# A change to a kernel

A Trainium2 kernel in raw Bass. Each change is traced through the code before it is run; then its result is given, and at the end why.

## The inputs

The reference program's inputs, by name, type and shape:

~~~text
L0_attn_x: float32 [16, 256, 128]
L0_attn_in_proj_w: float32 [512, 128]
L0_attn_conv_w: float32 [256, 1, 4]
L0_attn_conv_b: float32 [256]
L0_attn_x_proj_w: float32 [40, 256]
L0_attn_dt_proj_w: float32 [256, 8]
L0_attn_dt_proj_b: float32 [256]
L0_attn_A_log: float32 [256, 16]
L0_attn_D: float32 [256]
L0_attn_out_proj_w: float32 [128, 256]
L0_attn_ln1_g: float32 [128]
L0_attn_ln1_b: float32 [128]
L0_attn_ln2_g: float32 [128]
L0_attn_ln2_b: float32 [128]
L0_attn_ffn_w1: float32 [512, 128]
L0_attn_ffn_b1: float32 [512]
L0_attn_ffn_w2: float32 [128, 512]
L0_attn_ffn_b2: float32 [128]
L0_ffn_Wg: float32 [8, 128, 512]
L0_ffn_Wu: float32 [8, 128, 512]
L0_ffn_Wd: float32 [8, 512, 128]
~~~

## The kernel

This version passes the check below.

~~~python
from contextlib import ExitStack
import concourse.bass as bass
from concourse import mybir
F32 = mybir.dt.float32
F32R = mybir.dt.float32r
ALU = mybir.AluOpType
ACT = mybir.ActivationFunctionType
P = 128
EPS = 1e-5
DMA = 16
PACK = {}
_at = 0
for _name, _n in (("g1", 1), ("b1", 1), ("g2", 1), ("b2", 1), ("conv_w", 8), ("conv_b", 2),
                  ("dt_b", 2), ("D", 2), ("ffn_b1", 4), ("A_log", 32)):
    PACK[_name] = (_at, _at + _n)
    _at += _n
PACKED = _at
def build(nc, x, packed, win, xproj, dtproj, wout, w1, w2, ffn_b2, wg, wu, wd, out):
    B, L, DM = x.shape
    NE, _, FF = wg.shape
    NS = 16
    TOK = 512
    NCH = B * L // TOK
    NJ = TOK // P
    NB = TOK // L
    DI = win.shape[1] // 2
    NT = DI // P
    TAPS = 4
    FT = FF // P
    UNITS = NE * FT
    FFT = w1.shape[1] // P
    SLOTS = UNITS
    SWITCH = 20
    DA_RING, W_RING, GU_RING, SG_RING, HM_RING = 8, 2, 2, 2, 8
    BURST = 4
    POOL_ADDS = (1, 3, 5, 7, 9, 11, 13)
    BURST_AT = (4, 12, 20, 28)
    assert SLOTS == 2 * NS and DM == P and DA_RING == 2 * BURST
    BC = 2 * NS
    DTR = dtproj.shape[0]
    DT0 = 2 * BC
    XP = DT0 + DTR
    x_view = x.rearrange("(c b) (h p) d -> c p (b h) d", b=NB, p=P)
    out_view = out.rearrange("(c b) (h p) d -> c p (b h) d", b=NB, p=P)
    with ExitStack() as ctx:
        def sb(name, shape, dt=F32):
            return ctx.enter_context(nc.sbuf_tensor(name, shape, dt))
        def ps(name, shape):
            return ctx.enter_context(nc.psum_tensor(name, shape, F32))
        def sem(name):
            return ctx.enter_context(nc.semaphore(name))
        par = sb("par", [P, PACKED])
        a_neg = sb("a_neg", [P, NT, NS])
        win_sb = sb("win_sb", [P, 2 * DI])
        xproj_sb = sb("xproj_sb", [P, NT, XP])
        dtproj_sb = sb("dtproj_sb", [XP, DI])
        wout_sb = sb("wout_sb", [P, NT, DM])
        w1_sb = sb("w1_sb", [P, FFT * P])
        w2_sb = sb("w2_sb", [P, FFT, DM])
        b2_rows = sb("b2_rows", [P, DM])
        wg_hi = sb("wg_hi", [P, NE, FF], F32R)
        wg_lo = sb("wg_lo", [P, NE, FF], F32R)
        wu_hi = sb("wu_hi", [P, NE, FF], F32R)
        wu_lo = sb("wu_lo", [P, NE, FF], F32R)
        wd_sb = sb("wd_sb", [P, NE, FT, DM])
        ident = sb("ident", [P, P])
        ident_r = sb("ident_r", [P, P], F32R)
        pick = sb("pick", [2 * BC, BC])
        pick_r = sb("pick_r", [2 * BC, BC], F32R)
        minus_half = sb("minus_half", [P, NJ])
        one = sb("one", [P, 1])
        xf = sb("xf", [P, NJ, DM])
        xn1_hT = sb("xn1_hT", [P, TOK])
        xn1 = xn1_hT[:, :].rearrange("p (j d) -> p j d", d=DM)
        hT = xn1_hT
        xnT = sb("xnT", [P, TOK])
        xi = sb("xi", [P, NT, NB, L + TAPS - 1])
        xc = sb("xc", [P, NT, TOK])
        bcdt = sb("bcdt", [XP, TOK])
        sp_relu = sb("sp_relu", [P, NT, TOK])
        sz = sb("sz", [P, NT, TOK])
        bc = sb("bc", [2 * BC, TOK], F32R)
        bc_late = sb("bc_late", [2 * BC, TOK], F32R)
        dt = sb("dt", [P, NT, TOK])
        u = sb("u", [P, NT, TOK])
        b_rep = sb("b_rep", [P, 2, TOK])
        dA = sb("dA", [P, DA_RING, NT, NB, L])
        w = sb("w", [P, W_RING, NT, TOK])
        h = sb("h", [P, NT, TOK])
        y = sb("y", [P, NT, TOK])
        xb = sb("xb", [P, NJ, DM])
        x1 = sb("x1", [P, NJ, DM])
        xn2 = sb("xn2", [P, NJ, DM])
        fh = sb("fh", [P, FFT, TOK])
        sp_exp = fh[:, 0:NT, :]
        sp_log = fh[:, NT:2 * NT, :]
        y2 = fh[:, 0:NT, :]
        x_hi = sb("x_hi", [P, TOK], F32R)
        x_lo = sb("x_lo", [P, TOK], F32R)
        sg = sb("sg", [P, SG_RING, TOK])
        hm = sb("hm", [P, HM_RING, TOK])
        yT = xn2[:, :, :].rearrange("p j d -> p (j d)")
        w_stage = hm[:, :, :].rearrange("p (r e) f -> p r e f", e=2)
        res = sb("res", [P, NJ, DM])
        stats = sb("stats", [P, 4, NJ, 6])
        mv = sb("mv", [P, 4, NJ, 2])
        ve = sb("ve", [P, 4, NJ])
        rstd = sb("rstd", [P, 4, NJ])
        ps_g = ps("ps_g", [P, GU_RING, TOK])
        ps_u = ps("ps_u", [P, GU_RING, TOK])
        ps_y = ps("ps_y", [P, TOK])
        ps_b = ps("ps_b", [P, TOK])
        ps_c = ps("ps_c", [P, TOK])
        ps_m = ps("ps_m", [P, TOK])
        def col(name, k=0):
            return par[:, PACK[name][0] + k:PACK[name][0] + k + 1]
        par_loaded, small_loaded, wd_loaded = sem("par_loaded"), sem("small_loaded"), sem("wd_loaded")
        stage_loaded = [sem(f"stage_loaded{r}") for r in range(HM_RING // 2)]
        stage_hi, stage_lo = sem("stage_hi"), sem("stage_lo")
        ident_steps, consts_made, halves_made, a_exp, a_made = sem("ident_steps"), sem("consts_made"), sem("halves_made"), sem("a_exp"), sem("a_made")
        ring_zeroed, pads_zeroed = sem("ring_zeroed"), sem("pads_zeroed")
        xf_loaded, xb_loaded, stored = sem("xf_loaded"), sem("xb_loaded"), sem("stored")
        ln_steps = [sem(f"ln_steps{k}") for k in range(4)]
        ln_var = [sem(f"ln_var{k}") for k in range(4)]
        ln_rstd = [sem(f"ln_rstd{k}") for k in range(4)]
        ln_done = [sem(f"ln_done{k}") for k in range(4)]
        aggr_held = sem("aggr_held")
        m_full, m_free = sem("m_full"), sem("m_free")
        xi_ready = sem("xi_ready")
        conv_taps = sem("conv_taps")
        xc_ready = sem("xc_ready")
        sp_abs = sem("sp_abs")
        sp_exps = sem("sp_exps")
        sp_logs = sem("sp_logs")
        sp_rest = sem("sp_rest")
        sp_round = sem("sp_round")
        dt_ready, u_ready = sem("dt_ready"), sem("u_ready")
        bc_hi, bc_lo, bc_kept = sem("bc_hi"), sem("bc_lo"), sem("bc_kept")
        b_spread, c_spread, b_copied = sem("b_spread"), sem("c_spread"), sem("b_copied")
        dA_ready, w_ready = sem("dA_ready"), sem("w_ready")
        scanned, read_out, y_added = sem("scanned"), sem("read_out"), sem("y_added")
        y_begun = sem("y_begun")
        y2_ready = sem("y2_ready")
        x1_ready = sem("x1_ready")
        x_hi_ready = sem("x_hi_ready")
        gu_full, silu_ready, hm_ready, down_done = (
            sem("gu_full"), sem("silu_ready"), sem("hm_ready"), sem("down_done"))
        yT_ready = sem("yT_ready")
        def wait(eng, s, value):
            if not (isinstance(value, int) and value <= 0):
                eng.wait_ge(s, value)
        def has(i, off):
            return not isinstance(i, int) or 0 <= i + off < NCH
        M_USES = [(0, "z0", 0), (1, "z1", 0), (2, "turn1", 1), (3, "out_proj", -1), (4, "xi0", 1),
                  (7, "xi1", 1), (8, "turn2", -1), (9, "ffn1_0", -1), (10, "ffn1_1", -1), (11, "ffn1_2", -1),
                  (12, "ffn1_3", -1), (15, "ffn2", -1), (16, "x_proj", 1), (17, "dt0", 1), (18, "dt1", 1),
                  (19, "turn3", -1), (24, "turn4", -2)]
        LOOP0, LOOP1 = 2, NCH - 2
        def m_count(i, name):
            if not isinstance(i, int):
                return m_count(LOOP0, name) + (i - LOOP0) * len(M_USES)
            before = sum(has(j, off) for j in range(-1, i) for _, _, off in M_USES)
            names = [n for _, n, off in M_USES if has(i, off)]
            return before + names.index(name) + 1
        def add_to_y(eng, tt, i, n):
            g = i * NS + n
            eng.wait_ge(read_out, g + 1)
            if n == 0:
                eng.wait_ge(y_begun, 2 * (i + 1))
            wait(eng, y_added, g)
            tt(y[:, :, :], y[:, :, :], w[:, n % W_RING, :, :], ALU.add).then_inc(y_added, 1)
        ITER = list(range(-1, NCH + 2))
        def pipeline(eng, body):
            for i in ITER:
                if i < LOOP0 or i >= LOOP1:
                    body(i)
                elif i == LOOP0:
                    with eng.Fori(LOOP0, LOOP1) as r:
                        body(r)
        N_STAGE = 2 * NE // 2
        STAGE_RING = HM_RING // 2
        def stage_piece(i, k):
            at = {(0, 3 * p + 1): p for p in range(N_STAGE)}
            return at.get((i, k)) if isinstance(i, int) else None
        def unit_at(k):
            return (-2, UNITS - SWITCH + k) if k < SWITCH else (-1, k - SWITCH)
        def down_slot(j):
            burst = min(b for b in BURST_AT + (BURST_AT[0] + SLOTS,) if b > j)
            return burst + 2 if burst - j <= 3 else burst if burst - j <= 5 else j + 6
        block = ctx.enter_context(nc.Block())
        @block.sync
        def _(sp):
            sp.dma_start(xf[:, :, :], x_view[0, :, :, :]).then_inc(xf_loaded, DMA)
            sp.dma_start(par[:, :], packed).then_inc(par_loaded, DMA)
            sp.dma_start(win_sb[:, :], win).then_inc(small_loaded, DMA)
            sp.dma_start(xproj_sb[:, :, :], xproj.rearrange("(k p) n -> p k n", p=P)).then_inc(small_loaded, DMA)
            sp.dma_start(dtproj_sb[DT0:XP, :], dtproj).then_inc(small_loaded, DMA)
            sp.dma_start(wout_sb[:, :, :], wout.rearrange("(k p) n -> p k n", p=P)).then_inc(small_loaded, DMA)
            sp.dma_start(w1_sb[:, :], w1).then_inc(small_loaded, DMA)
            sp.dma_start(w2_sb[:, :, :], w2.rearrange("(k p) n -> p k n", p=P)).then_inc(small_loaded, DMA)
            sp.dma_start(b2_rows[:, :], ffn_b2).then_inc(small_loaded, DMA)
            def load_piece(s):
                src = (wg, wu)[s // (NE // 2)]
                e = 2 * (s % (NE // 2))
                wait(sp, stage_lo, s - STAGE_RING + 1)
                sp.dma_start(w_stage[:, s % STAGE_RING, :, :], src[e:e + 2, :, :].rearrange("e p f -> p e f")).then_inc(stage_loaded[s % STAGE_RING], DMA)
            for s in range(STAGE_RING):
                load_piece(s)
            sp.wait_ge(ln_done[0], 1)
            sp.dma_start(xf[:, :, :], x_view[1, :, :, :]).then_inc(xf_loaded, DMA)
            sp.dma_start(wd_sb[:, :, :, :], wd.rearrange("e (k p) d -> p e k d", p=P)).then_inc(wd_loaded, DMA)
            def body(i):
                if has(i, -1):
                    wait(sp, x1_ready, 3 * (i - 1))
                    sp.dma_start(xb[:, :, :], x_view[bass.ds(i - 1, 1), :, :, :].rearrange("c p j d -> p (c j) d")).then_inc(xb_loaded, DMA)
                if has(i, -2):
                    sp.wait_ge(m_free, m_count(i, "turn4"))
                    sp.dma_start(out_view[bass.ds(i - 2, 1), :, :, :].rearrange("c p j d -> p (c j) d"), res[:, :, :]).then_inc(stored, DMA)
                if has(i, 3):
                    wait(sp, ln_done[0], i + 3)
                    sp.dma_start(xf[:, :, :], x_view[bass.ds(i + 3, 1), :, :, :].rearrange("c p j d -> p (c j) d")).then_inc(xf_loaded, DMA)
            for i in ITER:
                if i < LOOP0 or i >= LOOP1 - 1:
                    body(i)
                    if i == -1:
                        for s in range(STAGE_RING, N_STAGE):
                            load_piece(s)
                elif i == LOOP0:
                    with sp.Fori(LOOP0, LOOP1 - 1) as r:
                        body(r)
            sp.wait_ge(stored, DMA * NCH)
        @block.tensor
        def _(pe):
            mm = nc.tensor.matmul
            def m_begin(i, name):
                wait(pe, m_free, m_count(i, name) - 1)
            def turn(dst, src):
                for j in range(NJ):
                    last = nc.tensor.transpose(dst[:, j * P:(j + 1) * P], src[:, j * P:(j + 1) * P], ident[:, :])
                return last
            def spread_b(c, n):
                if n == 0:
                    wait(pe, bc_lo, c + 1)
                wait(pe, b_copied, c * NS + n)
                mm(ps_b[:, :], pick_r[:, n:n + 1].to_broadcast([2 * BC, P]), bc[:, :],
                   start=True, stop=True).then_inc(b_spread, 1)
            def spread_c(c, n):
                if n == 0:
                    wait(pe, bc_kept, c + 1)
                wait(pe, read_out, c * NS + n)
                mm(ps_c[:, :], pick_r[:, NS + n:NS + n + 1].to_broadcast([2 * BC, P]), bc_late[:, :],
                   start=True, stop=True).then_inc(c_spread, 1)
            def up(c, k):
                e, f = divmod(k, FT)
                r = k % GU_RING
                g = c * UNITS + k
                if k == 0:
                    wait(pe, m_free, m_count(c + 1, "turn3"))
                if isinstance(c, int) and c == 0 and f == 0 and e % 2 == 0:
                    pe.wait_ge(stage_lo, N_STAGE)
                wait(pe, hm_ready, g - GU_RING + 1)
                for bank, hi, lo in ((ps_g, wg_hi, wg_lo), (ps_u, wu_hi, wu_lo)):
                    cols = slice(f * P, (f + 1) * P)
                    mm(bank[:, r, :], hi[:, e, cols], x_hi[:, :], start=True, stop=False)
                    mm(bank[:, r, :], hi[:, e, cols], x_lo[:, :], start=False, stop=False)
                    last = mm(bank[:, r, :], lo[:, e, cols], x_hi[:, :], start=False, stop=True)
                last.then_inc(gu_full, 1)
            def down(c, k):
                e, f = divmod(k, FT)
                if k == 0:
                    wait(pe, yT_ready, c)
                    if isinstance(c, int) and c == 0:
                        pe.wait_ge(wd_loaded, DMA)
                    mm(ps_y[:, :], ident_r[:, :], x_hi[:, :], start=True, stop=False)
                    mm(ps_y[:, :], ident_r[:, :], x_lo[:, :], start=False, stop=False)
                wait(pe, hm_ready, c * UNITS + k + 1)
                mm(ps_y[:, :], wd_sb[:, e, f, :], hm[:, k % HM_RING, :], start=False,
                   stop=(k == UNITS - 1)).then_inc(down_done, 1)
            def misc(i, name):
                m_begin(i, name)
                if name in ("z0", "z1"):
                    t = int(name[1])
                    mm(ps_m[:, :], win_sb[:, DI + t * P:DI + (t + 1) * P], xnT[:, :],
                       start=True, stop=True).then_inc(m_full, 1)
                elif name in ("xi0", "xi1"):
                    if name == "xi0":
                        wait(pe, m_free, m_count(i, "turn1"))
                    t = int(name[2])
                    mm(ps_m[:, :], win_sb[:, t * P:(t + 1) * P], xnT[:, :],
                       start=True, stop=True).then_inc(m_full, 1)
                elif name == "turn1":
                    wait(pe, ln_done[0], i + 2)
                    turn(ps_m, xn1[:, :, :].rearrange("p j d -> p (j d)")).then_inc(m_full, 1)
                elif name == "x_proj":
                    wait(pe, xc_ready, 2 * (i + 2))
                    for t in range(NT):
                        last = mm(ps_m[0:XP, :], xproj_sb[:, t, :], xc[:, t, :], start=(t == 0), stop=(t == NT - 1))
                    last.then_inc(m_full, 1)
                elif name in ("dt0", "dt1"):
                    t = int(name[2])
                    wait(pe, m_free, m_count(i, "x_proj"))
                    mm(ps_m[:, :], dtproj_sb[DT0:XP, t * P:(t + 1) * P], bcdt[DT0:XP, :],
                       start=True, stop=True).then_inc(m_full, 1)
                elif name == "out_proj":
                    wait(pe, y2_ready, i)
                    for j in range(NJ):
                        for t in range(NT):
                            last = mm(ps_m[:, j * P:(j + 1) * P], y2[:, t, j * P:(j + 1) * P], wout_sb[:, t, :],
                                      start=(t == 0), stop=(t == NT - 1))
                    last.then_inc(m_full, 1)
                elif name in ("turn2", "turn3"):
                    k = int(name[4]) - 1
                    wait(pe, ln_done[k], i)
                    turn(ps_m, xn2[:, :, :].rearrange("p j d -> p (j d)")).then_inc(m_full, 1)
                elif name.startswith("ffn1_"):
                    t = int(name[5])
                    wait(pe, m_free, m_count(i, "turn2"))
                    mm(ps_m[:, :], w1_sb[:, t * P:(t + 1) * P], hT[:, :], start=True, stop=True).then_inc(m_full, 1)
                elif name == "ffn2":
                    wait(pe, m_free, m_count(i, "ffn1_3"))
                    for j in range(NJ):
                        for t in range(FFT):
                            last = mm(ps_m[:, j * P:(j + 1) * P], fh[:, t, j * P:(j + 1) * P], w2_sb[:, t, :],
                                      start=(t == 0), stop=(t == FFT - 1))
                    last.then_inc(m_full, 1)
                elif name == "turn4":
                    wait(pe, yT_ready, i - 1)
                    turn(ps_m, yT).then_inc(m_full, 1)
            def body(i):
                for k in range(SLOTS):
                    for j in range(k - SLOTS, k):
                        if j + SLOTS > 0 and (down_slot(j) if j >= 0 else down_slot(j + SLOTS) - SLOTS) == k:
                            off, unit = unit_at(j) if j >= 0 else (-2, j + SLOTS - SWITCH)
                            if has(i, off):
                                down(i + off, unit)
                    if k % 2 == 0:
                        c, n = (0, k // 2 + 1) if k < SLOTS - 2 else (1, 0)
                        if has(i, c):
                            spread_b(i + c, n)
                    elif has(i, 0):
                        spread_c(i, k // 2)
                    off, unit = unit_at(k)
                    if has(i, off):
                        up(i + off, unit)
                    for slot, name, off in M_USES:
                        if slot == k and has(i, off):
                            misc(i, name)
            pe.wait_ge(consts_made, 3)
            pe.wait_ge(small_loaded, 7 * DMA)
            pipeline(pe, body)
        @block.scalar
        def _(act):
            fn = nc.scalar.activation
            def m_wait(i, name):
                act.wait_ge(m_full, m_count(i, name))
            def exps(c, n):
                g = c * NS + n
                wait(act, scanned, g - DA_RING + 1)
                for t in range(NT):
                    last = fn(dA[:, n % DA_RING, t, :, 1:L],
                              dt[:, t, :].rearrange("p (b l) -> p b l", b=NB)[:, :, 1:L],
                              ACT.Exp, scale=a_neg[:, t, n:n + 1])
                last.then_inc(dA_ready, 1)
            def burst(i, q):
                c, n0 = (i, (q + 1) * BURST) if q < 3 else (i + 1, 0)
                if q == 3:
                    wait(act, dt_ready, i + 2)
                for n in range(n0, n0 + BURST):
                    exps(c, n)
            def softplus_exp(i):
                act.wait_ge(sp_abs, 2 * (i + 2))
                fn(sp_exp, sp_exp, ACT.Exp, scale=-1.0).then_inc(sp_exps, 1)
            def softplus_log(i):
                act.wait_ge(sp_exps, i + 2)
                fn(sp_log, sp_exp, ACT.Ln, bias=1.0).then_inc(sp_logs, 1)
            def silu(c, k):
                g = c * UNITS + k
                act.wait_ge(gu_full, g + 1)
                wait(act, hm_ready, g - SG_RING + 1)
                fn(sg[:, k % SG_RING, :], ps_g[:, k % GU_RING, :], ACT.Silu).then_inc(silu_ready, 1)
            def copy_b(c, n):
                g = c * NS + n
                act.wait_ge(b_spread, g + 1)
                wait(act, w_ready, g - 1)
                fn(b_rep[:, n % 2, :], ps_b[:, :], ACT.Copy).then_inc(b_copied, 1)
            def begin_y(i):
                wait(act, y2_ready, i)
                for t in range(NT):
                    fn(y[:, t, :], xc[:, t, :], ACT.Copy, scale=col("D", t)).then_inc(y_begun, 1)
            def misc(i, name):
                m_wait(i, name)
                if name in ("z0", "z1"):
                    t = int(name[1])
                    wait(act, y2_ready, i)
                    fn(sz[:, t, :], ps_m[:, :], ACT.Silu).then_inc(m_free, 1)
                elif name == "turn1":
                    fn(xnT[:, :], ps_m[:, :], ACT.Identity, scale=col("g1"), bias=col("b1")).then_inc(m_free, 1)
                elif name in ("xi0", "xi1"):
                    t = int(name[2])
                    wait(act, sp_rest, 2 * (i + 1))
                    wait(act, u_ready, i + 1)
                    v = ps_m[:, :].rearrange("p (b l) -> p b l", b=NB)
                    fn(xi[:, t, :, TAPS - 1:], v, ACT.Copy).then_inc(xi_ready, 1)
                    fn(xc[:, t, :].rearrange("p (b l) -> p b l", b=NB), v, ACT.Copy,
                       scale=col("conv_w", TAPS * t + TAPS - 1)).then_inc(m_free, 1)
                elif name == "x_proj":
                    wait(act, bc_lo, i + 1)
                    fn(bcdt[:, :], ps_m[0:XP, :], ACT.Copy).then_inc(m_free, 1)
                elif name in ("dt0", "dt1"):
                    t = int(name[2])
                    if t == 0:
                        wait(act, dt_ready, i + 1)
                        if has(i, -1):
                            wait(act, m_full, m_count(i, "ffn2"))
                    fn(sp_exp[:, t, :], ps_m[:, :], ACT.Abs, bias=col("dt_b", t)).then_inc(sp_abs, 1)
                    fn(sp_relu[:, t, :], ps_m[:, :], ACT.Relu, bias=col("dt_b", t)).then_inc(m_free, 1)
                elif name == "turn2":
                    fn(hT[:, :], ps_m[:, :], ACT.Identity, scale=col("g2"), bias=col("b2")).then_inc(m_free, 1)
                elif name.startswith("ffn1_"):
                    t = int(name[5])
                    if t == 0 and has(i, 0):
                        wait(act, dt_ready, i + 1)
                    fn(fh[:, t, :], ps_m[:, :], ACT.Relu, bias=col("ffn_b1", t)).then_inc(m_free, 1)
                elif name == "turn3":
                    wait(act, gu_full, UNITS * (i - 1))
                    fn(x_hi[:, :], ps_m[:, :], ACT.Copy).then_inc(x_hi_ready, 1)
            def split_hi(s):
                dst = (wg_hi, wu_hi)[s // (NE // 2)]
                e = 2 * (s % (NE // 2))
                act.wait_ge(stage_loaded[s % STAGE_RING], DMA * (s // STAGE_RING + 1))
                fn(dst[:, e:e + 2, :], w_stage[:, s % STAGE_RING, :, :], ACT.Copy).then_inc(stage_hi, 1)
            def conv_silu(i, t):
                act.wait_ge(conv_taps, (TAPS - 1) * (2 * (i + 1) + t + 1))
                fn(xc[:, t, :], xc[:, t, :], ACT.Silu, bias=col("conv_b", t)).then_inc(xc_ready, 1)
            def body(i):
                for k in range(SLOTS):
                    if k % 2 == 0:
                        c, n = (0, k // 2 + 1) if k < SLOTS - 2 else (1, 0)
                        if has(i, c):
                            copy_b(i + c, n)
                    if k == 1 and has(i, 0):
                        begin_y(i)
                    if k in BURST_AT:
                        q = BURST_AT.index(k)
                        if has(i, 0 if q < 3 else 1):
                            burst(i, q)
                        if q == 2 and has(i, 1):
                            softplus_exp(i)
                    if k == 23 and has(i, -2):
                        act.wait_ge(down_done, UNITS * (i - 1))
                        fn(yT, ps_y[:, :], ACT.Copy).then_inc(yT_ready, 1)
                    off, unit = unit_at(k)
                    if has(i, off):
                        silu(i + off, unit)
                    for slot, name, off in M_USES:
                        if slot == k and has(i, off) and name not in ("out_proj", "ffn2", "turn4"):
                            misc(i, name)
                    if k in (9, 11) and has(i, 1):
                        conv_silu(i, 0 if k == 9 else 1)
                    if k == 24 and has(i, 1):
                        softplus_log(i)
                    if stage_piece(i, k) is not None:
                        split_hi(stage_piece(i, k))
            act.wait_ge(par_loaded, DMA)
            lo, hi = PACK["A_log"]
            fn(a_neg[:, :, :].rearrange("p t n -> p (t n)"), par[:, lo:hi], ACT.Exp).then_inc(a_exp, 1)
            act.wait_ge(a_made, 1)
            act.wait_ge(ring_zeroed, 1)
            act.wait_ge(pads_zeroed, 1)
            pipeline(act, body)
        @block.vector
        def _(dve):
            tt, ts, stt = nc.vector.tensor_tensor, nc.vector.tensor_scalar, nc.vector.scalar_tensor_tensor
            def ln_stats(k, c, src):
                for j in range(NJ):
                    last = nc.vector.bn_stats(stats[:, k, j, :], src[:, j * P:(j + 1) * P])
                last.then_inc(ln_steps[k], 1)
                dve.wait_ge(ln_steps[k], 2 * c + 1)
                dve.sem_inc(aggr_held, 1)
                for j in range(NJ):
                    last = nc.vector.bn_aggr(mv[:, k, j, :], stats[:, k, j, :])
                last.then_inc(ln_steps[k], 1)
                dve.wait_ge(ln_steps[k], 2 * c + 2)
                ts(ve[:, k, :], mv[:, k, :, 1], EPS, None, ALU.add).then_inc(ln_var[k], 1)
            def ln_norm(k, c, dst, src):
                dve.wait_ge(ln_rstd[k], c + 1)
                for j in range(NJ):
                    last = ts(dst[:, j, :], src[:, j * P:(j + 1) * P], mv[:, k, j, 0:1], rstd[:, k, j:j + 1],
                              ALU.subtract, ALU.mult)
                return last
            def norm1(c):
                ln_norm(0, c, xn1, flat(xf)).then_inc(ln_done[0], 1)
            def flat(tile):
                return tile[:, :, :].rearrange("p j d -> p (j d)")
            def scan(i, n):
                g = i * NS + n
                dve.wait_ge(dA_ready, g + 1)
                dve.wait_ge(w_ready, g + 1)
                wait(dve, read_out, g)
                nc.vector.tensor_tensor_scan(
                    flat(h), dA[:, n % DA_RING, :, :, :].rearrange("p t b l -> p (t b l)"),
                    w[:, n % W_RING, :, :].rearrange("p t l -> p (t l)"), 0.0, ALU.mult, ALU.add).then_inc(scanned, 1)
            def read(i, n):
                g = i * NS + n
                dve.wait_ge(scanned, g + 1)
                dve.wait_ge(c_spread, g + 1)
                tt(w[:, n % W_RING, :, :], h[:, :, :], ps_c[:, :].unsqueeze(1).to_broadcast([P, NT, TOK]),
                   ALU.mult).then_inc(read_out, 1)
            def gate(i):
                dve.wait_ge(y_added, NS * i)
                dve.wait_ge(m_free, m_count(i - 1, "z1"))
                if has(i, 0):
                    dve.wait_ge(dt_ready, i + 1)
                tt(y2, y[:, :, :], sz[:, :, :], ALU.mult).then_inc(y2_ready, 1)
            def residual1(i):
                dve.wait_ge(xb_loaded, DMA * i)
                dve.wait_ge(m_full, m_count(i, "out_proj"))
                tt(flat(x1), flat(xb), ps_m[:, :], ALU.add).then_inc(m_free, 1)
                dve.wait_ge(m_free, m_count(i, "out_proj"))
                ln_stats(1, i - 1, flat(x1))
            def residual3(i):
                dve.wait_ge(x1_ready, 3 * i)
                dve.wait_ge(m_full, m_count(i, "ffn2"))
                tt(flat(x1), flat(x1), ps_m[:, :], ALU.add).then_inc(m_free, 1)
                dve.wait_ge(m_free, m_count(i, "ffn2"))
                ln_stats(2, i - 1, flat(x1))
            def conv(i, t):
                dve.wait_ge(m_free, m_count(i, f"xi{t}"))
                acc = xc[:, t, :].rearrange("p (b l) -> p b l", b=NB)
                for k in range(TAPS - 1):
                    if k:
                        dve.wait_ge(conv_taps, (TAPS - 1) * (2 * (i + 1) + t) + k)
                    stt(acc, xi[:, t, :, k:k + L], col("conv_w", TAPS * t + k), acc,
                        ALU.mult, ALU.add).then_inc(conv_taps, 1)
            def times(c, k):
                g = c * UNITS + k
                dve.wait_ge(silu_ready, g + 1)
                wait(dve, down_done, g - HM_RING + 1)
                tt(hm[:, k % HM_RING, :], sg[:, k % SG_RING, :], ps_u[:, k % GU_RING, :], ALU.mult).then_inc(hm_ready, 1)
            def split_bc(i):
                dve.wait_ge(m_free, m_count(i, "x_proj"))
                wait(dve, b_spread, NS * (i + 1))
                wait(dve, bc_kept, i + 1)
                nc.vector.tensor_copy(bc[:, :], bcdt[0:2 * BC, :]).then_inc(bc_hi, 1)
                dve.wait_ge(bc_hi, i + 2)
                tt(bc[BC:2 * BC, :], bcdt[BC:2 * BC, :], bc[BC:2 * BC, :].bitcast(F32), ALU.subtract).then_inc(bc_lo, 1)
            def recur(i, k):
                n = k // 2
                if k % 2 == 0:
                    scan(i, n)
                else:
                    read(i, n)
                    if n not in POOL_ADDS:
                        add_to_y(dve, tt, i, n)
            def body(i):
                for k in range(SLOTS):
                    if k == 0 and has(i, -1):
                        gate(i)
                    if k == 28 and has(i, 1):
                        split_bc(i)
                    if has(i, 0) and (k in BURST_AT or k - 1 in BURST_AT):
                        recur(i, k)
                    for j in {**{b: () for b in BURST_AT}, **{b + 1: (b, b + 1) for b in BURST_AT}}.get(k, (k,)):
                        off, unit = unit_at(j)
                        if has(i, off):
                            times(i + off, unit)
                    if k == 19 and has(i, -1):
                        dve.wait_ge(x_hi_ready, i)
                        tt(x_lo[:, :], ps_m[:, :], x_hi[:, :].bitcast(F32), ALU.subtract).then_inc(m_free, 1)
                    if has(i, 0) and not (k in BURST_AT or k - 1 in BURST_AT):
                        recur(i, k)
                    if k == 3 and has(i, -1):
                        residual1(i)
                    if k == 6 and has(i, -1):
                        ln_norm(1, i - 1, xn2, flat(x1)).then_inc(ln_done[1], 1)
                    if k == 7 and has(i, 1):
                        conv(i, 0)
                    if k == 9 and has(i, 1):
                        conv(i, 1)
                    if k == 15 and has(i, -1):
                        residual3(i)
                    if k == 17 and has(i, -1):
                        ln_norm(2, i - 1, xn2, flat(x1)).then_inc(ln_done[2], 1)
                    if k == 22 and has(i, 1):
                        dve.wait_ge(sp_exps, i + 2)
                        ts(xi[:, :, :, TAPS - 1:], sp_exp.rearrange("p t (b l) -> p t b l", b=NB), 1.0, -1.0,
                           ALU.add, ALU.add).then_inc(sp_round, 1)
                    if k == 24 and has(i, -2):
                        dve.wait_ge(m_full, m_count(i, "turn4"))
                        ln_stats(3, i - 2, ps_m[:, :])
                    if k == 26 and has(i, -2):
                        wait(dve, stored, DMA * (i - 2))
                        ln_norm(3, i - 2, res, ps_m[:, :]).then_inc(m_free, 1)
                    if k == 26 and has(i, 2):
                        dve.wait_ge(xf_loaded, DMA * (i + 3))
                        ln_stats(0, i + 2, flat(xf))
                    if k == 30 and has(i, 2):
                        dve.wait_ge(m_full, m_count(i, "turn1"))
                        if has(i, -1):
                            dve.wait_ge(m_full, m_count(i, "ffn1_3"))
                        norm1(i + 2)
            dve.wait_ge(xf_loaded, DMA)
            ln_stats(0, 0, flat(xf))
            norm1(0)
            nc.vector.memset(dA[:, :, :, :, 0:1], 0.0).then_inc(ring_zeroed, 1)
            nc.vector.memset(xi[:, :, :, 0:TAPS - 1], 0.0).then_inc(pads_zeroed, 1)
            dve.wait_ge(a_exp, 1)
            ts(a_neg[:, :, :], a_neg[:, :, :], -1.0, None, ALU.mult).then_inc(a_made, 1)
            pipeline(dve, body)
        @block.gpsimd
        def _(pool):
            tt = nc.gpsimd.tensor_tensor
            def rsqrt(k, c):
                pool.wait_ge(ln_var[k], c + 1)
                tt(rstd[:, k, :], ve[:, k, :], minus_half[:, :], ALU.pow).then_inc(ln_rstd[k], 1)
            def dbx(c, n):
                g = c * NS + n
                pool.wait_ge(b_copied, g + 1)
                wait(pool, y_added, g - W_RING + 1)
                if n == 0:
                    pool.wait_ge(u_ready, c + 1)
                tt(w[:, n % W_RING, :, :], u[:, :, :], b_rep[:, n % 2, :].unsqueeze(1).to_broadcast([P, NT, TOK]),
                   ALU.mult).then_inc(w_ready, 1)
            def softplus_sum(i, part):
                e = sp_exp.rearrange("p t (b l) -> p t b l", b=NB)
                if part == 0:
                    pool.wait_ge(sp_round, i + 2)
                    pool.wait_ge(sp_logs, i + 2)
                    tt(e, e, xi[:, :, :, TAPS - 1:], ALU.subtract).then_inc(sp_rest, 1)
                elif part == 1:
                    pool.wait_ge(sp_rest, 2 * (i + 1) + 1)
                    tt(sp_log, sp_log, sp_exp, ALU.add).then_inc(sp_rest, 1)
                else:
                    pool.wait_ge(sp_rest, 2 * (i + 2))
                    pool.wait_ge(m_free, m_count(i, "dt1"))
                    wait(pool, dA_ready, NS * (i + 1))
                    tt(dt[:, :, :], sp_relu[:, :, :], sp_log, ALU.add).then_inc(dt_ready, 1)
            def residual2(i):
                pool.wait_ge(ln_done[1], i)
                tt(x1[:, :, :], x1[:, :, :], xb[:, :, :], ALU.add).then_inc(x1_ready, 1)
                pool.wait_ge(x1_ready, 3 * (i - 1) + 1)
                tt(x1[:, :, :], x1[:, :, :], b2_rows[:, :].unsqueeze(1).to_broadcast([P, NJ, DM]), ALU.add).then_inc(x1_ready, 2)
            def scale_xc(i):
                pool.wait_ge(dt_ready, i + 2)
                wait(pool, w_ready, NS * (i + 1))
                tt(u[:, :, :], dt[:, :, :], xc[:, :, :], ALU.mult).then_inc(u_ready, 1)
            def keep_bc(i):
                pool.wait_ge(bc_lo, i + 2)
                wait(pool, c_spread, NS * (i + 1))
                tt(bc_late[:, :], bc[:, :].bitcast(F32), one[0:2 * BC, :].to_broadcast([2 * BC, TOK]), ALU.mult).then_inc(bc_kept, 1)
            def split_lo(s):
                hi, lo = ((wg_hi, wg_lo), (wu_hi, wu_lo))[s // (NE // 2)]
                e = 2 * (s % (NE // 2))
                pool.wait_ge(stage_hi, s + 1)
                tt(lo[:, e:e + 2, :], w_stage[:, s % STAGE_RING, :, :], hi[:, e:e + 2, :].bitcast(F32),
                   ALU.subtract).then_inc(stage_lo, 1)
            def body(i):
                for k in range(SLOTS):
                    for ln, slot, off in ((1, 4, -1), (2, 16, -1), (3, 25, -2), (0, 28, 2)):
                        if k == slot and has(i, off):
                            rsqrt(ln, i + off)
                    if k == 9 and has(i, -1):
                        residual2(i)
                    if k % 2 == 0 and has(i, 0) and k // 2 - 1 in POOL_ADDS:
                        add_to_y(pool, tt, i, k // 2 - 1)
                    if k % 2 == 0 and k < SLOTS - 2 and has(i, 0):
                        dbx(i, k // 2 + 1)
                    if k == SLOTS - 2 and has(i, 1):
                        dbx(i + 1, 0)
                    if k in (24, 25, 26) and has(i, 1):
                        softplus_sum(i, k - 24)
                    if k == SLOTS - 3 and has(i, 1):
                        scale_xc(i)
                    if k == SLOTS - 1 and has(i, 1):
                        keep_bc(i)
                    if stage_piece(i, k) is not None:
                        split_lo(stage_piece(i, k))
            nc.gpsimd.memset(minus_half[:, :], -0.5).then_inc(halves_made, 1)
            nc.gpsimd.memset(one[:, :], 1.0).then_inc(halves_made, 1)
            nc.gpsimd.memset(ident[:, :], 0.0).then_inc(ident_steps, 1)
            nc.gpsimd.memset(pick[:, :], 0.0).then_inc(ident_steps, 1)
            pool.wait_ge(ident_steps, 2)
            nc.gpsimd.affine_select(out=ident[:, :], in_=ident[:, :], compare_op=ALU.not_equal, fill=1.0,
                                    base=0, pattern=[[-1, P]], channel_multiplier=1).then_inc(consts_made, 1)
            for part in range(2):
                nc.gpsimd.affine_select(out=pick[:, :], in_=pick[:, :], compare_op=ALU.not_equal, fill=1.0,
                                        base=-part * BC, pattern=[[-1, BC]], channel_multiplier=1).then_inc(ident_steps, 1)
                pool.wait_ge(ident_steps, 3 + part)
            pool.wait_ge(consts_made, 1)
            pool.wait_ge(halves_made, 2)
            rsqrt(0, 0)
            nc.gpsimd.tensor_copy(ident_r[:, :], ident[:, :]).then_inc(consts_made, 1)
            nc.gpsimd.tensor_copy(pick_r[:, :], pick[:, :]).then_inc(consts_made, 1)
            pipeline(pool, body)
def kernel(L0_attn_x, L0_attn_in_proj_w, L0_attn_conv_w, L0_attn_conv_b, L0_attn_x_proj_w, L0_attn_dt_proj_w,
           L0_attn_dt_proj_b, L0_attn_A_log, L0_attn_D, L0_attn_out_proj_w, L0_attn_ln1_g, L0_attn_ln1_b,
           L0_attn_ln2_g, L0_attn_ln2_b, L0_attn_ffn_w1, L0_attn_ffn_b1, L0_attn_ffn_w2, L0_attn_ffn_b2,
           L0_ffn_Wg, L0_ffn_Wu, L0_ffn_Wd):
    import numpy as np
    import concourse.bacc as bacc
    from concourse.bass_utils import run_bass_kernel_spmd
    def channels(a, tail=1):
        a = np.asarray(a).reshape(-1, P, tail)
        return a.transpose(1, 0, 2).reshape(P, -1)
    parts = {
        "g1": channels(L0_attn_ln1_g), "b1": channels(L0_attn_ln1_b),
        "g2": channels(L0_attn_ln2_g), "b2": channels(L0_attn_ln2_b),
        "conv_w": channels(L0_attn_conv_w, 4), "conv_b": channels(L0_attn_conv_b),
        "dt_b": channels(L0_attn_dt_proj_b), "D": channels(L0_attn_D),
        "ffn_b1": channels(L0_attn_ffn_b1), "A_log": channels(L0_attn_A_log, 16),
    }
    xp = np.asarray(L0_attn_x_proj_w)
    rank = np.asarray(L0_attn_dt_proj_w).shape[1]
    arrays = {
        "x": np.asarray(L0_attn_x),
        "packed": np.concatenate([parts[k] for k in PACK], axis=1),
        "win": np.asarray(L0_attn_in_proj_w).T,
        "xproj": np.concatenate([xp[rank:], xp[rank:], xp[:rank]], axis=0).T,
        "dtproj": np.asarray(L0_attn_dt_proj_w).T,
        "wout": np.asarray(L0_attn_out_proj_w).T,
        "w1": np.asarray(L0_attn_ffn_w1).T,
        "w2": np.asarray(L0_attn_ffn_w2).T,
        "ffn_b2": np.broadcast_to(np.asarray(L0_attn_ffn_b2), (P, P)),
        "wg": np.asarray(L0_ffn_Wg), "wu": np.asarray(L0_ffn_Wu), "wd": np.asarray(L0_ffn_Wd),
    }
    arrays = {k: np.ascontiguousarray(v) for k, v in arrays.items()}
    nc = bacc.Bacc("TRN2", target_bir_lowering=False, num_devices=1, dynamic_dma_scratch_size=1024)
    args = {k: nc.dram_tensor(k, v.shape, mybir.dt.from_np(v.dtype), kind="ExternalInput").ap()
            for k, v in arrays.items()}
    out = nc.dram_tensor("out", arrays["x"].shape, F32, kind="ExternalOutput").ap()
    build(nc, **args, out=out)
    r = run_bass_kernel_spmd(nc, [arrays], core_ids=[0])
    return r.results[0]["out"]
~~~

## The check

Each version is built for the chip and then run in the instruction-level simulator with its race detector on. The run must end, and the outputs must be finite and agree with the reference within bounds. A version can fail by a data race, a semaphore race, a deadlock, NaN or inf, wrong values, a read of memory that it has not written, or a refusal by the build. The simulator fills memory that was never written with NaN and refuses most reads of bytes that still belong to an earlier tile.

## Change 1, to the kernel above

~~~diff
--- before.py
+++ after.py
@@ -151,7 +151,7 @@
                 eng.wait_ge(s, value)
         def has(i, off):
             return not isinstance(i, int) or 0 <= i + off < NCH
-        M_USES = [(0, "z0", 0), (1, "z1", 0), (2, "turn1", 1), (3, "out_proj", -1), (4, "xi0", 1),
+        M_USES = [(1, "z0", 0), (2, "z1", 0), (3, "turn1", 1), (4, "out_proj", -1), (5, "xi0", 1),
                   (7, "xi1", 1), (8, "turn2", -1), (9, "ffn1_0", -1), (10, "ffn1_1", -1), (11, "ffn1_2", -1),
                   (12, "ffn1_3", -1), (15, "ffn2", -1), (16, "x_proj", 1), (17, "dt0", 1), (18, "dt1", 1),
                   (19, "turn3", -1), (24, "turn4", -2)]
@@ -184,6 +184,12 @@
             return at.get((i, k)) if isinstance(i, int) else None
         def unit_at(k):
             return (-2, UNITS - SWITCH + k) if k < SWITCH else (-1, k - SWITCH)
+        def in_burst(k):
+            return any(b <= k < b + 4 for b in BURST_AT)
+        def c_state(k):
+            if in_burst(k):
+                return k // 2 if k in BURST_AT or k - 2 in BURST_AT else None
+            return k // 2 if k % 2 == 1 else None
         def down_slot(j):
             burst = min(b for b in BURST_AT + (BURST_AT[0] + SLOTS,) if b > j)
             return burst + 2 if burst - j <= 3 else burst if burst - j <= 5 else j + 6
@@ -333,12 +339,12 @@
                             off, unit = unit_at(j) if j >= 0 else (-2, j + SLOTS - SWITCH)
                             if has(i, off):
                                 down(i + off, unit)
-                    if k % 2 == 0:
-                        c, n = (0, k // 2 + 1) if k < SLOTS - 2 else (1, 0)
+                    if k % 2 == 1:
+                        c, n = divmod(k // 2 + 2, NS)
                         if has(i, c):
                             spread_b(i + c, n)
-                    elif has(i, 0):
-                        spread_c(i, k // 2)
+                    if has(i, 0) and c_state(k) is not None:
+                        spread_c(i, c_state(k))
                     off, unit = unit_at(k)
                     if has(i, off):
                         up(i + off, unit)
@@ -434,8 +440,8 @@
                 fn(xc[:, t, :], xc[:, t, :], ACT.Silu, bias=col("conv_b", t)).then_inc(xc_ready, 1)
             def body(i):
                 for k in range(SLOTS):
-                    if k % 2 == 0:
-                        c, n = (0, k // 2 + 1) if k < SLOTS - 2 else (1, 0)
+                    if k % 2 == 1:
+                        c, n = divmod(k // 2 + 2, NS)
                         if has(i, c):
                             copy_b(i + c, n)
                     if k == 1 and has(i, 0):
@@ -556,21 +562,21 @@
                 for k in range(SLOTS):
                     if k == 0 and has(i, -1):
                         gate(i)
-                    if k == 28 and has(i, 1):
-                        split_bc(i)
-                    if has(i, 0) and (k in BURST_AT or k - 1 in BURST_AT):
-                        recur(i, k)
-                    for j in {**{b: () for b in BURST_AT}, **{b + 1: (b, b + 1) for b in BURST_AT}}.get(k, (k,)):
-                        off, unit = unit_at(j)
-                        if has(i, off):
-                            times(i + off, unit)
+                    if k in BURST_AT and has(i, 0):
+                        for j in range(k, k + 4):
+                            recur(i, j)
+                            if j == 5 and has(i, -1):
+                                residual1(i)
+                    elif k == 4 and has(i, -1):
+                        residual1(i)
+                    off, unit = unit_at(k)
+                    if has(i, off):
+                        times(i + off, unit)
                     if k == 19 and has(i, -1):
                         dve.wait_ge(x_hi_ready, i)
                         tt(x_lo[:, :], ps_m[:, :], x_hi[:, :].bitcast(F32), ALU.subtract).then_inc(m_free, 1)
-                    if has(i, 0) and not (k in BURST_AT or k - 1 in BURST_AT):
+                    if has(i, 0) and not in_burst(k):
                         recur(i, k)
-                    if k == 3 and has(i, -1):
-                        residual1(i)
                     if k == 6 and has(i, -1):
                         ln_norm(1, i - 1, xn2, flat(x1)).then_inc(ln_done[1], 1)
                     if k == 7 and has(i, 1):
@@ -594,6 +600,8 @@
                     if k == 26 and has(i, 2):
                         dve.wait_ge(xf_loaded, DMA * (i + 3))
                         ln_stats(0, i + 2, flat(xf))
+                    if k == 27 and has(i, 1):
+                        split_bc(i)
                     if k == 30 and has(i, 2):
                         dve.wait_ge(m_full, m_count(i, "turn1"))
                         if has(i, -1):
@@ -656,7 +664,7 @@
                    ALU.subtract).then_inc(stage_lo, 1)
             def body(i):
                 for k in range(SLOTS):
-                    for ln, slot, off in ((1, 4, -1), (2, 16, -1), (3, 25, -2), (0, 28, 2)):
+                    for ln, slot, off in ((1, 5, -1), (2, 16, -1), (3, 25, -2), (0, 28, 2)):
                         if k == slot and has(i, off):
                             rsqrt(ln, i + off)
                     if k == 9 and has(i, -1):
~~~

### Trace

1. Hunks in order.
 - `M_USES`: z0, z1, turn1, out_proj and xi0 each move one slot later. List order is the same. Touches `ps_m`, `m_full`, `m_free`.
 - New helpers `in_burst` and `c_state`.
 - Tensor body: `spread_b` moves to odd slots with `divmod(k // 2 + 2, NS)`; `spread_c` follows `c_state`. Touches `ps_b`, `ps_c`, `b_spread`, `c_spread`.
 - Scalar body: `copy_b` gets the same new slots (`b_rep`, `b_copied`).
 - Vector body: four `recur` calls run together at slots 4, 12, 20 and 28; `times` is no longer shifted; `residual1` moves inside the burst at slot 4; `split_bc` moves from before the slot-28 work to the end of slot 27.
 - Pool body: `rsqrt(1)` moves from slot 4 to slot 5.

2. Are the state sequences still complete? For odd k, `k // 2 + 2` gives 2 at k=1, 15 at k=27, then (1,0) at 29 and (1,1) at 31. At i=-1, slots 29 and 31 issue chunk 0 states 0 and 1; at i=NCH-1 `has(i, 1)` drops them. `c_state` yields 0..15 at slots 1, 3, 4, 6, 9, 11, 12, 14, 17, 19, 20, 22, 25, 27, 28, 30. Every state appears once, in order, so the semaphore counts keep their meaning.

3. Is `b_rep`, with two slots, overwritten too early now that copies run ahead? `copy_b` has `wait(act, w_ready, g - 1)`. For (i+1,1), g-1 = 16(i+1), meaning dbx(i,15) is done, the last user of slot 1. For (i+1,0) the value is 16i+15, meaning dbx(14) is done. On chunk 0 the values are -1 and 0, and the wait is skipped with nothing earlier to protect. `ps_b` is guarded by `wait(pe, b_copied, c * NS + n)`. Both are exact.

4. `split_bc` at slot 27 overwrites `bc`. It waits `b_spread` >= 16(i+1), so state 15 of chunk i must have been spread. That is Tensor slot 27, before `up` there. It waits `b_copied` 16i+15: `copy_b(14)`, Scalar slot 25, which needs dbx(12), Pool slot 22, which needs state 10 added, Vector slot 20. None of these depends on Vector slot 27 or later. The earlier reader `keep_bc` is covered by `wait(dve, bc_kept, i + 1)`. The consumer `spread_b(i+1,0)` at Tensor slot 29 waits `bc_lo` i+2, which Vector now raises before its slot-28 burst.

5. That order matters: could the burst at 28 wait on Tensor slot 30 while Tensor slot 29 waits on Vector? `read(15)` needs `spread_c(15)` at Tensor slot 30. On the way, `spread_b(i+1,0)` needs `bc_lo` (slot 27, done) and `b_copied` 16i+16 (`copy_b(15)`, Scalar slot 27, needing dbx(13), Pool slot 24). `up` at 28 and 29 waits `hm_ready` g-1, meaning the products of slots 26 and 27, both issued before the burst. At slot 30 the downs come first: `down_slot` sends j=25, 26, 27 there, again already multiplied. `spread_c(15)` precedes `up` at 30, which alone needs times(28). No cycle forms.

6. `scan(15)` needs dbx(15), Pool slot 28. Ahead of it there: `rsqrt(0)` needs Vector slot 26; add(13) needs read(13), Vector slot 27. dbx(15) needs `y_added` 16i+14, satisfied by that add. Vector's add(14) waits the same add(13). The burst therefore advances with Pool inside slot 28.

7. Slot 4 burst. `read(2)` needs `spread_c(2)`, Tensor slot 4, which waits `read_out` 16i+2 from slot 3. add(2) needs add(1), Pool slot 4. Next, Tensor slot 5 holds xi0, whose `m_begin` needs out_proj's `m_free`, raised by `residual1`; and `read(3)` needs Tensor slot 6. With `residual1` after all four calls this would be a cycle. The line `if j == 5 and has(i, -1): residual1(i)` puts it after add(2) and before scan(3). It needs `m_full` for out_proj, Tensor slot 4, whose predecessor turn1 is freed by Scalar slot 3. Tensor then passes slot 5 and reaches `spread_c(3)`.

8. dbx(3) at Pool slot 4 needs `copy_b(3)`, Scalar slot 3, and `y_added` 16i+2. With `rsqrt(1)` at slot 5, it is not held behind `residual1`. `ln_norm(1)` at Vector slot 6 waits `ln_rstd`, which Pool slot 5 supplies, and Vector has already passed `residual1`.

9. Bursts at 12 and 20. At 12: add(6) needs add(5), Pool slot 12; dbx(7) needs `copy_b(7)`, Scalar slot 11; Tensor slot 14 has downs 9 to 11 and no ps_m use. Slot 12's ffn1_3 only needs ffn1_2 freed by Scalar slot 11. At 20: turn3 is freed by the `x_lo` subtraction in Vector slot 19, before the burst, so `up` at 20 can start its new chunk; `spread_c(11)` is at 22, with down j=17, 18, 19 ready. The dA ring: `exps` of n=12..15 at Scalar slot 20 need at most `scanned` 16i+8, state 7, in the burst at 12.

10. `hm` ring: times at slot k needs the down of the product eight slots earlier. Slot 12 needs j=4, down at 10; slot 15 needs j=7, down at 12; next slot 1 needs j=25, down at 30. All precede, since `times` now follows the burst.

11. The `ps_m` moves. z0 now follows `begin_y` in Scalar slot 1. Both wait `y2_ready` i, raised by Vector slot 0; `sz` is rewritten only after `gate` read it. add(0) waits `y_begun` 2(i+1), issued in Scalar slot 1. turn1 overwrites `xnT` after its `m_full`, which follows z0 and z1; matmuls complete in program order by the Trainium skill's TensorE page. xi0 at Scalar slot 5 still precedes `conv(i, 0)` at 7, which waits its `m_free`. `m_count` depends on list order, unchanged.

12. Memory hazards in the burst: `scan(3)` overwrites `h` after `wait(dve, read_out, g)`; `read` overwrites `w` after `scanned`; dbx reuses `w[n % 2]` only after `y_added` g-1. The Trainium skill's VectorE page warns that same-engine read-after-write needs a semaphore; the add waits `read_out` g+1 and `ln_stats` keeps its `ln_steps` waits, so that holds. `ps_c` is rewritten only after `read_out`.

13. Edges. i=-1: no burst and no residual. i=0: burst without `residual1`, and no out_proj in the ps_m chain. i=NCH: no burst, so `elif k == 4 and has(i, -1)` runs `residual1`, before times(4); out_proj follows `up` at 4, which needs only the product of slot 2. In the register loop every `has` is true, matching the middle trips traced.

14. Weighing: no ordering is lost and no cycle closes. The riskiest place is `residual1` against xi0 and `spread_c(3)`, closed by the `j == 5` line; next is `split_bc` against slot 29, closed by placing it at 27. The forecast is a pass.

Verdict before the run: it passes the check (chance of passing: 88 in 100).

### Result

The version passed the check.

## Why change 1 passed

A near version deadlocked:

~~~text
DeadlockException: Deadlock detected!
simulate(): machine quiescent with 7 timeline(s) still parked — deadlock:
  Core 0: ACT waits for PE, PE waits for ACT.
  The program has branches, so an instruction said to be still to come may never run.
  Core 0: ACT is stuck at I-2731 (EventSemaphore, just before kernel.py:409): m_full (Sem136) is 18 and must be >= 19. PE I-292 (Matmult, kernel.py:295) would add 1, but comes 1 instruction after I-291, where PE is stuck; 66 more instructions would add to it.
[cut]
~~~

From that version to this one:

~~~diff
--- before.py
+++ after.py
@@ -566,5 +566,7 @@
                         for j in range(k, k + 4):
                             recur(i, j)
-                    if k == 4 and has(i, -1):
+                            if j == 5 and has(i, -1):
+                                residual1(i)
+                    elif k == 4 and has(i, -1):
                         residual1(i)
                     off, unit = unit_at(k)
~~~

The tightest place is the burst at slot 4 when `residual1` also runs. `read(3)` needs `spread_c(3)`, since `c_state(6)` is 3. Tensor reaches slot 6 only past xi0 at slot 5, whose `m_begin` waits `m_free` up to out_proj's increment. Vector gives that increment in `residual1`. `if j == 5 and has(i, -1):` puts `residual1` after state 2 is added and before `scan(3)`, so Tensor is released before Vector needs its slot 6. `residual1` needs only work already reachable: the load of `xb`, and out_proj at Tensor slot 4, after Scalar freed turn1.

The near version called `residual1` after all four `recur` calls: Vector in `read(3)` waits for Tensor, and Tensor waits for Vector. The message fits. Uses of `ps_m` number 6 at i=-1 and 8 at i=0, so at i=1 z0 is 15, z1 16, turn1 17, out_proj 18 and xi0 19. ACT waiting for `m_full` 19 with 18 reached is xi0's reader; the stuck PE instruction just before the matmul is likely `m_begin`'s wait on `m_free`. The printed part names only the ACT and PE side, so the Vector link comes from the code. The deciding rule is the code's: each queue is in order, so a producer must not stand behind a consumer that needs a later slot of the engine waiting for it.

The trace in hindsight. Step 7 decided it: it named the cycle that would arise with `residual1` after all four calls, which is the near version's deadlock, and closed it with the `j == 5` line. Step 8 closed the companion risk, `rsqrt(1)` held ahead of add(1) on Pool. Recounted, the `c_state` slots, the `b_copied` and `w_ready` values, the down slots (9 to 11 at 14, 17 to 19 at 22, 25 to 27 at 30) and the last trips agree with the code. The pass settles the simulator's orderings at slots 12, 20, 27 and 28; a chip was not run.

To carry over. When several steps of one engine are run together as a burst, list, for each step of the burst, what the other engines must pass in their own slots to feed it. Check that every increment they need on the way from the bursting engine is issued there before that step.
